# A change to a kernel

A Trainium2 kernel in raw Bass. Each change is traced through the code before it is run; then its result is given, and at the end why.

## The inputs

From the reference program:

~~~python
kernel_name = 'mk_decoder_preln_d1_seqx_r8_eb07d1'
~~~

The reference program's inputs, by name, type and shape:

~~~text
x: float32 [4, 256, 256]
ctx_2048: float32 [4, 512, 256]
mask_1xSxS2_ff0: float32 [1, 256, 512]
L0_attn_W_DKV: float32 [256, 64]
L0_attn_b_DKV: float32 [64]
L0_attn_W_UK: float32 [64, 256]
L0_attn_b_UK: float32 [256]
L0_attn_W_UV: float32 [64, 256]
L0_attn_b_UV: float32 [256]
L0_attn_W_DQ: float32 [256, 64]
L0_attn_b_DQ: float32 [64]
L0_attn_W_UQ: float32 [64, 256]
L0_attn_b_UQ: float32 [256]
L0_attn_W_QR: float32 [64, 64]
L0_attn_b_QR: float32 [64]
L0_attn_W_KR: float32 [256, 64]
L0_attn_b_KR: float32 [64]
L0_xattn_Wq: float32 [256, 2048]
L0_xattn_bq: float32 [2048]
L0_xattn_Wk: float32 [256, 512]
L0_xattn_bk: float32 [512]
L0_xattn_Wv: float32 [256, 512]
L0_xattn_bv: float32 [512]
L0_xattn_Wo: float32 [2048, 256]
L0_xattn_qn_w: float32 [128]
L0_xattn_kn_w: float32 [128]
L0_ffn_gate_w: float32 [15, 256]
L0_ffn_w1: float32 [15, 176, 256]
L0_ffn_w2: float32 [15, 256, 176]
L0_ffn_w3: float32 [15, 176, 256]
L0_ffn_sw1: float32 [176, 256]
L0_ffn_sw2: float32 [256, 176]
L0_ffn_sw3: float32 [176, 256]
~~~

## The kernel

This version passes the check below. Parts that the changes do not touch are left out, as marked.

~~~python
from contextlib import ExitStack
import numpy as np
import concourse.bass as bass
from concourse import mybir
F32 = mybir.dt.float32
F32R = mybir.dt.float32r
ALU = mybir.AluOpType
ACT = mybir.ActivationFunctionType
X = mybir.AxisListType.X
P = 128
B, T, D = 4, 256, 256
NT = B * T // P
TB = T // P
C = D // P
LN_EPS = 1e-5
NH, DC = 16, 64
DH, DR = D // NH, DC // NH
DQ = DH + DR
HW = 64
KS = 3 * DQ
KM = KS + 2
VW = 32
NP = NH // 2
SA_SCALE = float(DQ) ** -0.5
SE, XH, KV, HD = 512, 16, 4, 128
KT_ = SE // P
GR = XH // KV
GW = GR * HD
RMS_EPS = 1e-6
XSCALE = float(HD) ** -0.5
NE, INTER = 15, 176
IH = INTER // 2
EW = 16
XG = 4
NSLOT = (2 * B * T - NE) // P + NE
FINITE_LOW = -3.0e38
def xattn_tasks():
    tasks = {}
    def put(slot, *task):
        tasks.setdefault(slot, []).append(task)
    for b in range(B):
        lead = 8 * (4 * b - 2) if b else -19
        own = 8 * (4 * b - 1) if b else -10
        put(lead + 0, "LNV", b)
        put(lead + 0, "CT", b, 0)
        put(lead + 2, "CT", b, 1)
        put(lead + 2, "LNW", b)
        put(lead + 3, "XT", b)
        for kt in range(KT_):
            put(own - 3 + kt, "KP", b, kt)
            put(own - 1 + kt, "SS", "K", b, kt)
            put(own + 1 + kt, "VP", b, kt)
        put(own + 2, "VE", "K", b)
        put(own + 3, "NW", "K", b)
    for n in range(B * KV):
        own = 8 * (n - 1) if n else -10
        for qt in range(TB):
            put(own - 1 + 2 * qt, "QP", n, qt)
            put(own + 1 + 2 * qt, "SS", "Q", n, qt)
        put(own + 3, "VE", "Q", n)
        put(own + 4, "NW", "Q", n)
        put(own + (4 if n % KV else 5), "KT", n)
        for qt in range(TB):
            put(own + 5 + qt, "QT", n, qt)
        put(own + 6, "VS", n)
    return tasks
EVACUATED = ("CT", "XT", "KP", "VP", "QP", "KT", "QT")
def layer(nc, x, ctx_in, mask, W_DKV, b_DKV, W_UK, b_UK, W_UV, b_UV, W_DQ, b_DQ, W_UQ, b_UQ, W_QR, b_QR,
          W_KR, b_KR, Wq, bq, Wk, bk, Wv, bv, Wo, qn_w, kn_w, gate_wT, w13T, w2T, rope_cs, out):
    es = ExitStack()
    with es:
        def sb(name, shape, dt=F32, stack=es):
            return stack.enter_context(nc.sbuf_tensor(name, shape, dt))
        def sem(name):
            return es.enter_context(nc.semaphore(name))
        ps = [es.enter_context(nc.psum_tensor(f"bank{i}", [P, 512], F32)) for i in range(8)]
        xs = sb("xs", [P, NT, D])
        ident = sb("ident", [P, P])
        OFF_K, OFF_V, OFF_Q, W_COLS = 0, C * KV * HD, 2 * C * KV * HD, 2 * C * KV * HD + C * XH * HD
        Wkvq = [sb(f"Wkvq{i}", [P, W_COLS], F32R) for i in "hl"]
        bias_hl = sb("bias_hl", [98, 2, 512], F32R)
# ... lines 82 to 86 left out
        lnv = sb("lnv", [P, 16])
        r0 = sb("r0", [P, 16])
        nwt = sb("nwt", [P, 16])
        rln = sb("rln", [P, NT])
        upper = sb("upper", [P, P])
        onesf = sb("onesf", [P, P])
        iota_e = sb("iota_e", [P, EW])
        iota_t = sb("iota_t", [P, NT])
        iota_j = sb("iota_j", [P, 32])
        esA = ExitStack()
        es.enter_context(esA)
        w1 = sb("w1", [P, C, 192], F32, esA)
        w2kv = sb("w2kv", [DC, 2 * D], F32, esA)
        w2q = sb("w2q", [P, D + DC], F32, esA)
        b1 = sb("b1", [P, 192], F32, esA)
        b2 = sb("b2", [P, 832], F32, esA)
        cs = sb("cs", [P, TB, 2, 4], F32, esA)
        xn = sb("xn", [P, 2, D], F32, esA)
        xnT = sb("xnT", [P, 2, C, P], F32, esA)
        c1 = sb("c1", [P, 2, 128], F32, esA)
        rr = sb("rr", [P, 3, 2, DC], F32, esA)
        cT = sb("cT", [P, 2, P], F32, esA)
        cat = sb("cat", [P, 2, 2, NH, DQ], F32, esA)
        rp1 = sb("rp1", [P, 2 * NH, DR], F32, esA)
        rp2 = sb("rp2", [P, 2 * NH, DR], F32, esA)
        qks = sb("qks", [P, 2, 2, NH, HW], F32R, esA)
        wraw = sb("wraw", [P, 2, 512], F32, esA)
        braw = sb("braw", [6, 512], F32, esA)
        bsp = [sb(f"bsp{i}", [6, 512], F32R, esA) for i in "hl"]
        qkw = sb("qkw", [P, 2], F32, esA)
        zeros = sb("zeros", [P, D], F32, esA)
        qkT = sb("qkT", [P, 2, NP, B * T], F32R, esA)
        va = sb("va", [P, NT, NH, VW], F32, esA)
        oTs = sb("oTs", [P, 2, 2 * T], F32, esA)
        mneg = sb("mneg", [P, 2, TB, NH], F32, esA)
        msp = sb("msp", [P, TB, 2, 2, NP], F32R, esA)
        mT = sb("mT", [32, 2, T], F32R, esA)
# ... lines 124 to 170 left out
        before = sb("before", [P, NT + 1, EW], F32, esF)
# ... lines 172 to 185 left out
        hT = sb("hT", [IH, 2, 2, P], F32, esF)
        ys = sb("ys", [P, 2, D], F32, esF)
        yg = [sb(f"yg{i}", [P, NT, D], F32, esF) for i in range(2)]
        esF.close()
        xg_dram = nc.dram_tensor("rows_by_slot", (NSLOT * P, D), F32, kind="Internal").ap()
        yg_dram = nc.dram_tensor("results_by_slot", (NSLOT * P, D), F32, kind="Internal").ap()
        ld_small, ld_b, ld_mask, ld_ctx, st_out, mrow = [
            sem(n) for n in ("ld_small", "ld_b", "ld_mask", "ld_ctx", "st_out", "mrow_moved")]
        act_self, dve_self, pool_self = sem("act_self"), sem("dve_self"), sem("pool_self")
        consts = sem("consts_ready")
        w_read, w_split, b_split, qkw_read = sem("w_chunk_read"), sem("w_split"), sem("b_split"), sem("qkw_read")
        var_ready, r0_ready, rln_ready = sem("var_ready"), sem("r0_ready"), sem("rln_ready")
        xn_ready, xnT_ps, xnT_ready, c_ps, c_ready, cT_ps, cT_ready, kvq_ps, cat_ready = [
            sem(n) for n in ("xn_ready", "xnT_ps", "xnT_ready", "c_ps", "c_ready", "cT_ps", "cT_ready",
                             "kvq_ps", "cat_ready")]
        kvq_read = sem("kvq_read")
        hi_ready, lo_ready, qk_ps, qkA, qkD = [sem(n) for n in ("hi_ready", "lo_ready", "qk_ps", "qk_by_act", "qk_by_dve")]
        s1_ps, s1_max, m_hi, m_lo, mT_ps, mT_ready = [
            sem(n) for n in ("s1_ps", "s1_max", "m_hi", "m_lo", "mT_ps", "mT_ready")]
        sT_ps, pTs_ready, o_ps, oTs_ready, o_rows, x1_ready = [
            sem(n) for n in ("sT_ps", "pTs_ready", "o_ps", "oTs_ready", "o_rows", "x1_ready")]
        ld_x = [sem(f"ld_x{i}") for i in range(2)]
        m_ps, ctx_hi, ctx_lo, xT_hi, xT_lo = [sem(n) for n in ("m_ps", "ctx_hi", "ctx_lo", "xT_hi", "xT_lo")]
        bias_placed, wo_high, wo_split, w_high = [sem(n) for n in ("bias_placed", "wo_high", "wo_split", "w_high")]
# ... lines 210 to 217 left out
        ld_e, zeroed, zero_src = [sem(n) for n in ("ld_experts", "xg_zeroed", "zero_src")]
# ... lines 219 to 235 left out
            for g in range(KV):
                chunks.append((OFF_Q + XH * HD * c + GW * g, Wq[rows, g * GW:(g + 1) * GW]))
        wo_chunks = [Wo[i * 2 * P:(i + 1) * 2 * P, :].rearrange("(h p) n -> p h n", p=P) for i in range(XH // 2)]
        def stage_slots():
            return range(NT + 4)
        TURN_BANKS = (5, 6, 7, 2)
        M_LAG, P2_LAG, PV_LAG, TURN_LAG = 17, 24, 2, 3
        UNITS = B * NH
        side = {}
        tasks = xattn_tasks()
        FIRST, LAST = min(tasks), 8 * B * KV + 7
        for s in range(FIRST, LAST):
            for task in tasks.get(s, ()):
# ... lines 249 to 259 left out
        def released(task):
            kind, *a = task
            if kind in ("KP", "QP"):
                return raw_ready, norm_unit[(kind[0], *a)] + 1
            return {"CT": lambda b, c: (ctx_lo, C * b + c + 1), "XT": lambda b: (xT_lo, b + 1),
                    "VP": lambda b, kt: (v_ready, KT_ * b + kt + 1), "KT": lambda n: (kT_lo, n + 1),
                    "QT": lambda n, qt: (qT_lo, TB * n + qt + 1)}[kind](*a)
        def products_of(s):
            return [t for t in tasks.get(s - 1, ()) if t[0] in EVACUATED]
        def other_work(s):
            return [t for t in tasks.get(s, ()) if t[0] not in EVACUATED]
        def side_bank(task):
            return ps[6 + side[task] % 2]
        block = es.enter_context(nc.Block())
        @block.sync
        def _(sp):
            sp.dma_start(xs[:, 0:TB, :], x_dram[:, 0:TB, :]).then_inc(ld_x[0], 16)
            sp.dma_start(xs[:, TB:NT, :], x_dram[:, TB:NT, :]).then_inc(ld_x[1], 16)
            w1_parts = ((0, W_DKV), (DC, W_DQ), (2 * DC, W_KR))
            for off, w in w1_parts:
                sp.dma_start(w1[:, :, off:off + DC], w.rearrange("(c p) n -> p c n", p=P)).then_inc(ld_small, 16)
            for off, v, n in ((0, b_DKV, DC), (DC, b_DQ, DC), (2 * DC, b_KR, DC)):
                sp.dma_start(b1[:, off:off + n], v.rearrange("(a n) -> a n", a=1).to_broadcast([P, n])).then_inc(ld_small, 16)
            sp.dma_start(w2kv[:, 0:D], W_UK).then_inc(ld_small, 16)
            sp.dma_start(w2kv[:, D:2 * D], W_UV).then_inc(ld_small, 16)
            sp.dma_start(w2q[DC:P, 0:D], W_UQ).then_inc(ld_small, 16)
            sp.dma_start(w2q[DC:P, D:D + DC], W_QR).then_inc(ld_small, 16)
            for off, v, n in ((0, b_UK, D), (D, b_UV, D), (2 * D, b_UQ, D), (3 * D, b_QR, DC)):
                sp.dma_start(b2[:, off:off + n], v.rearrange("(a n) -> a n", a=1).to_broadcast([P, n])).then_inc(ld_small, 16)
            sp.dma_start(cs[:], rope_cs).then_inc(ld_small, 16)
            for row, v in ((0, bq), (4, bk), (5, bv)):
                sp.dma_start(braw[row:row + v.shape[0] // 512, :], v.rearrange("(a n) -> a n", n=512)).then_inc(ld_b, 16)
            sp.dma_start(qkw[:, 0:1], qn_w.rearrange("(p a) -> p a", a=1)).then_inc(ld_b, 16)
            sp.dma_start(qkw[:, 1:2], kn_w.rearrange("(p a) -> p a", a=1)).then_inc(ld_b, 16)
            for i, (off, src) in enumerate(chunks):
                if i >= 2:
                    sp.wait_ge(w_split, i - 1)
                if i == 2:
                    sp.wait_ge(b_split, 3)
                    for j in range(6):
                        for part in range(2):
                            row = 32 * (j % 4) + part
                            sp.dma_start(bias_hl[row:row + 1, j // 4, :].bitcast(F32), bsp[part][j:j + 1, :].bitcast(F32)).then_inc(bias_placed, 16)
                sp.dma_start(wraw[:, i % 2, :], src).then_inc(ld_w[i % 2], 16)
            sp.wait_ge(zero_src, 1)
            sp.dma_start(xg_dram.rearrange("(j p) d -> p j d", p=P),
                         zeros[:].unsqueeze(1).to_broadcast([P, NSLOT, D])).then_inc(zeroed, 16)
            sp.wait_ge(s1_ps, 1)
            sp.wait_ge(w_split, len(chunks))
            sp.wait_ge(bias_placed, 16 * 12)
            sp.wait_ge(zeroed, 16)
            for i in range(2):
                sp.dma_start(wraw2[:, i, :].rearrange("p (h n) -> p h n", h=2), wo_chunks[i]).then_inc(ld_wo[i], 16)
            sp.dma_start(craw[:], ctx_in[0].rearrange("(k p) d -> p k d", p=P)).then_inc(ld_ctx, 16)
            sp.dma_start(msk[:], mask.rearrange("a (j p) e -> p (a j) e", p=P)).then_inc(ld_mask, 16)
            for b in range(B):
                if b:
                    sp.wait_ge(mrow, 64 * b)
                sp.wait_ge(mT_ready, b + 1)
                for jj in range(2):
                    for part in range(2):
                        row = jj * 16 + part * 8
                        to = 64 * jj + KS + part
                        sp.dma_start(qkT[to:to + 1, 0, :, b * T:(b + 1) * T].bitcast(F32), mT[row:row + 8, b % 2, :].bitcast(F32)).then_inc(mrow, 16)
            for b in range(1, B):
                sp.wait_ge(m_ps, side[("CT", b - 1, 1)] + 1)
                sp.dma_start(craw[:], ctx_in[b].rearrange("(k p) d -> p k d", p=P)).then_inc(ld_ctx, 16)
            sp.wait_ge(x2_ready, B)
            sp.dma_start(gw[:, :, 0:NE], gate_wT.rearrange("(c p) e -> p c e", p=P)).then_inc(ld_shared, 16)
            sp.dma_start(w13[:, NE, :, :], w13T[NE].rearrange("(c p) n -> p c n", p=P)).then_inc(ld_shared, 16)
            sp.dma_start(w2s[:, NE, :, :], w2T[NE].rearrange("(c p) n -> p c n", p=IH)).then_inc(ld_shared, 16)
            for e in range(0, NE, 5):
                sp.dma_start(w13[:, e:e + 5].rearrange("p e c n -> p (e c) n"),
                             w13T[e:e + 5].rearrange("e (c p) n -> p (e c) n", p=P)).then_inc(ld_e, 16)
                sp.dma_start(w2s[:, e:e + 5].rearrange("p e c n -> p (e c) n"),
                             w2T[e:e + 5].rearrange("e (c p) n -> p (e c) n", p=IH)).then_inc(ld_e, 16)
            xg_rows = xg_dram.rearrange("(j p) d -> p j d", p=P)
            yg_rows = yg_dram.rearrange("(j p) d -> p j d", p=P)
            def load(j, buf):
                sp.dma_start(xg[:, buf:buf + 1, :], xg_rows[:, bass.ds(j, 1), :]).then_inc(xg_ld[buf], 16)
            def store(j, par):
                sp.wait_ge(y_read, j + NT + 1)
                sp.dma_start(yg_rows[:, bass.ds(j, 1), :], ys[:, par:par + 1, :]).then_inc(y_st[par], 16)
# ... lines 343 to 355 left out
            for t in range(NT):
                sp.wait_ge(done, t + 1)
                sp.dma_start(out_dram[:, t, :], xs[:, t, :]).then_inc(st_out, 16)
            sp.wait_ge(st_out, 16 * NT)
        @block.gpsimd
        def _(pool):
            n_self = 0
            def link(ins):
                nonlocal n_self
                n_self += 1
                ins.then_inc(pool_self, 1)
                pool.wait_ge(pool_self, n_self)
            link(pool.memset(ident[:], 0.0))
            link(pool.memset(qks[:].bitcast(F32), 0.0))
            link(pool.memset(va[:], 0.0))
            pool.memset(va[:, :, :, DH:DH + 1], 1.0).then_inc(consts, 1)
            pool.affine_select(out=ident[:], in_=ident[:], compare_op=ALU.not_equal, fill=1.0, base=0,
                               pattern=[[-1, P]], channel_multiplier=1).then_inc(consts, 1)
            pool.memset(qks[:, :, 1, :, KS:KM].bitcast(F32), 1.0).then_inc(consts, 1)
            pool.memset(ones2[:].bitcast(F32), 1.0).then_inc(consts, 1)
            pool.memset(zeros[:], 0.0).then_inc(zero_src, 1)
            pool.memset(onesf[:], 1.0).then_inc(pool_self, 1)
            link(pool.memset(upper[:], 1.0))
            n_self += 1
            pool.wait_ge(pool_self, n_self)
            pool.affine_select(out=upper[:], in_=upper[:], compare_op=ALU.is_gt, fill=0.0, base=0, pattern=[[1, P]],
                               channel_multiplier=-1).then_inc(consts, 1)
            pool.iota(iota_e[:], pattern=[[1, EW]], base=0, channel_multiplier=0,
                      allow_small_or_imprecise_dtypes=True).then_inc(consts, 1)
            pool.iota(iota_t[:], pattern=[[P, NT]], base=0, channel_multiplier=0,
                      allow_small_or_imprecise_dtypes=True).then_inc(consts, 1)
            pool.iota(iota_j[:], pattern=[[1, 32]], base=0, channel_multiplier=0,
                      allow_small_or_imprecise_dtypes=True).then_inc(consts, 1)
            pool.wait_ge(ld_b, 16 * 5)
            link(pool.tensor_tensor(wqk[:], qkw[:, 0:1], qkw[:, 1:2], ALU.mult))
            pool.tensor_scalar(wqk[:], wqk[:], XSCALE, None, ALU.mult).then_inc(b_split, 1)
            pool.tensor_copy(bsp[0][:], braw[:]).then_inc(b_split, 1)
            pool.wait_ge(b_split, 2)
            pool.tensor_tensor(bsp[1][:], braw[:], bsp[0][:].bitcast(F32), ALU.subtract).then_inc(b_split, 1)
            def split_weights(i):
                off, _ = chunks[i]
                pool.wait_ge(w_high, i + 1)
                pool.tensor_tensor(Wkvq[1][:, off:off + 512], wraw[:, i % 2, :], Wkvq[0][:, off:off + 512].bitcast(F32),
                                   ALU.subtract).then_inc(w_split, 1)
# ... lines 400 to 408 left out
            def square(u, raw):
                pool.wait_ge(raw_ready, u + 1)
                if u >= 2:
                    pool.wait_ge(ss_ready, u - 1)
                pool.tensor_tensor(sq[:, u % 2, :], raw, raw, ALU.mult).then_inc(sq_ready, 1)
# ... lines 414 to 417 left out
            for s in range(FIRST, LAST):
                for kind, *a in products_of(s) + other_work(s):
# ... lines 420 to 423 left out
                    if kind == "NW":
# ... lines 425 to 427 left out
                        v = raw[:].rearrange("p k (g d) -> p (k g) d", d=HD)
                        pool.tensor_tensor(v, v, r[:].unsqueeze(2).to_broadcast([P, 4 * tiles, HD]), ALU.mult).then_inc(normed, 1)
                    if kind == "VS":
                        n, = a
# ... lines 432 to 436 left out
                        pool.tensor_tensor(vS[1][:, n % 2], src, vS[0][:, n % 2].bitcast(F32), ALU.subtract).then_inc(v_split, 1)
            pool.wait_ge(zeroed, 16)
            pool.wait_ge(xn3_ready, NT)
            pool.wait_ge(slots_ready, 1)
# ... lines 441 to 444 left out
            for par in range(2):
                pool.wait_ge(y_st[par], 16 * (NSLOT // 2))
            for t in range(NT):
                for k in range(2):
# ... lines 449 to 452 left out
        def _(act):
            n_self = 0
            def link(ins):
                nonlocal n_self
                n_self += 1
                ins.then_inc(act_self, 1)
                act.wait_ge(act_self, n_self)
            def rsqrt_guess(n, ready, at, done):
                act.wait_ge(ready, at)
                link(nc.scalar.activation(lnv[:, 0:n], ve[:, 0:n], ACT.Ln))
                nc.scalar.activation(r0[:, 0:n], lnv[:, 0:n], ACT.Exp, scale=-0.5).then_inc(done, 1)
            act.preload_act_table_set("natural_log_exp_and_others")
            rsqrt_guess(TB, var_ready, 1, r0_ready)
            rsqrt_guess(NT - TB, var_ready, 2, r0_ready)
            for k in stage_slots():
                t = k - 2
                if 0 <= t < NT:
                    act.wait_ge(cT_ps, t + 1)
                    if t >= 2:
                        act.wait_ge(kvq_ps, t - 1)
# ... lines 473 to 480 left out
                if 0 <= t < NT:
# ... lines 482 to 487 left out
                    act.copy(dst[:, 0:NH, DQ:2 * DQ], src[:, 0:NH, :])
                    act.copy(dst[:, NH:2 * NH, 2 * DQ:KS], src[:, NH:2 * NH, :]).then_inc(hi_ready, 1)
                t = k - 4
                if 0 <= t < NT:
                    for g in range(2):
                        act.wait_ge(qk_ps, 4 * t + g + 1)
                        act.copy(qkT[:, 0, 4 * g:4 * g + 4, t * P:(t + 1) * P],
                                 ps[TURN_BANKS[g]][:].rearrange("p (a n) -> p a n", a=4)).then_inc(qkA, 1)
                off, _ = chunks[k]
                act.wait_ge(ld_w[k % 2], 16 * (k // 2 + 1))
                act.copy(Wkvq[0][:, off:off + 512], wraw[:, k % 2, :]).then_inc(w_high, 1)
            for u in range(UNITS + P2_LAG + PV_LAG + 2):
                i = (u - P2_LAG) // 4
                if u % 4 == 0 and 0 <= i < len(wo_chunks):
                    if 1 <= i < len(wo_chunks) - 1:
                        act.wait_ge(wo_split, i)
                        act.dma_start(wraw2[:, (i + 1) % 2, :].rearrange("p (h n) -> p h n", h=2),
                                      wo_chunks[i + 1]).then_inc(ld_wo[(i + 1) % 2], 16)
                    act.wait_ge(ld_wo[i % 2], 16 * (i // 2 + 1))
                    act.copy(WoS[0][:, 2 * i:2 * i + 2, :].rearrange("p h n -> p (h n)"),
                             wraw2[:, i % 2, :]).then_inc(wo_high, 1)
                b = (u - M_LAG + 1) // NH
                if u >= M_LAG - 1 and (u - M_LAG + 1) % NH == 0 and b < B:
                    act.wait_ge(s1_max, NH * (b + 1))
                    if b:
# ... lines 513 to 515 left out
                    if b >= 2:
                        act.wait_ge(mrow, 64 * (b - 1))
                    act.copy(mT[:, b % 2, :], ps[(17 * b + 16) % 2][0:32, 0:T]).then_inc(mT_ready, 1)
                v = u - P2_LAG
# ... lines 520 to 532 left out
            for s in range(FIRST, LAST):
# ... lines 534 to 586 left out
                if 0 <= s < 8 * B * KV:
                    act.wait_ge(S_masked, s + 1)
                    nc.scalar.activation(pb[:, s % 3, :], pb[:, s % 3, :], ACT.Exp, bias=nmax[:, s % 3:s % 3 + 1], scale=-1.0,
                                         accum_out=psm[:, s % 3:s % 3 + 1]).then_inc(exp_done, 1)
                for kind, *a in other_work(s):
                    if kind == "LNV":
                        rsqrt_guess(TB, var_ready, 3 + a[0], r0_ready)
                    if kind == "VE":
                        n = norm_chain[tuple(a)]
                        rsqrt_guess(16 if a[0] == "K" else 8, rk_var, n + 1, rk_r0)
            rsqrt_guess(NT, var_ready, 3 + B, r0_ready)
            for u in range(4):
                act.wait_ge(x3_ps, u + 1)
                act.copy(xn3T[:, u // 2, (u % 2) * 512:(u % 2 + 1) * 512], ps[u][:]).then_inc(x3_T, 1)
            act.wait_ge(lgm_ready, 1)
            nc.scalar.activation(lge[:], lg[:], ACT.Exp).then_inc(lge_ready, 1)
            def silu(i, par):
                act.wait_ge(up_ps, i + 1)
                nc.scalar.activation(sg[:, par, :], ps[2 + par][:, 0:INTER], ACT.Silu).then_inc(sg_ready, 1)
            def turn_rows(j, par):
                act.wait_ge(xg_ps, j + 1)
                act.copy(xgT[:, par].rearrange("p c n -> p (c n)"), ps[par][:, 0:D]).then_inc(xgT_ready, 1)
# ... lines 609 to 616 left out
            with act.Fori(0, NSLOT // 2 - 1) as k:
                for par in range(2):
# ... lines 619 to 621 left out
                    turn_rows(j + 1, par)
            act.wait_ge(hh_ready, NT + NSLOT - 2)
            silu(NT + NSLOT - 1, 1)
        @block.vector
        def _(dve):
            n_self = 0
            def link(ins):
                nonlocal n_self
                n_self += 1
                ins.then_inc(dve_self, 1)
                dve.wait_ge(dve_self, n_self)
            def polish(n, ready, at, r, done):
                dve.wait_ge(ready, at)
                link(dve.tensor_tensor(nwt[:, 0:n], r0[:, 0:n], r0[:, 0:n], ALU.mult))
                link(dve.tensor_tensor(nwt[:, 0:n], nwt[:, 0:n], ve[:, 0:n], ALU.mult))
                link(dve.tensor_scalar(nwt[:, 0:n], nwt[:, 0:n], -0.5, 1.5, ALU.mult, ALU.add))
                dve.tensor_tensor(r, r0[:, 0:n], nwt[:, 0:n], ALU.mult).then_inc(done, 1)
            def row_stats(tiles):
                for i, t in enumerate(tiles):
                    link(dve.bn_stats(stats[:, t % 2, :], xs[:, t, :]))
                    link(dve.bn_aggr(mv[:, t, :], stats[:, t % 2, :]))
                dve.tensor_scalar(ve[:, 0:len(tiles)], mv[:, tiles[0]:tiles[-1] + 1, 1], LN_EPS, None, ALU.add).then_inc(var_ready, 1)
            dve.wait_ge(ld_x[0], 16)
            row_stats(range(TB))
            polish(TB, r0_ready, 1, rln[:, 0:TB], rln_ready)
            dve.wait_ge(ld_x[1], 16)
            row_stats(range(TB, NT))
            polish(NT - TB, r0_ready, 2, rln[:, TB:NT], rln_ready)
            dve.wait_ge(rln_ready, 2)
            for k in stage_slots():
                t = k
                if 0 <= t < NT:
                    if t >= 2:
                        dve.wait_ge(xnT_ps, t - 1)
                    dve.tensor_scalar(xn[:, t % 2, :], xs[:, t, :], mv[:, t, 0:1], rln[:, t:t + 1], ALU.subtract,
                                      ALU.mult).then_inc(xn_ready, 1)
                t = k - 3
                if 0 <= t < NT:
                    dve.wait_ge(kvq_ps, t + 1)
                    if t >= 2:
                        dve.wait_ge(lo_ready, 2 * (t - 1))
                        dve.wait_ge(hi_ready, t - 1)
                    def heads(a):
                        return a.rearrange("p (h d) -> p h d", h=NH)
                    dve.tensor_tensor(cat[:, t % 2, 1, :, 0:DH], heads(ps[3][:, 0:D]), heads(b2[:, 0:D]), ALU.add)
                    if t == 0:
                        dve.wait_ge(consts, 1)
                    dve.tensor_tensor(va[:, t, :, 0:DH], heads(ps[3][:, D:2 * D]), heads(b2[:, D:2 * D]), ALU.add)
                    dve.tensor_tensor(cat[:, t % 2, 0, :, 0:DH], heads(ps[4][:, 0:D]), heads(b2[:, 2 * D:3 * D]), ALU.add)
                    dve.tensor_tensor(rr[:, t % 3, 0, :], ps[4][:, D:D + DC], b2[:, 3 * D:3 * D + DC],
                                      ALU.add).then_inc(kvq_read, 1)
                    dve.wait_ge(kvq_read, t + 1)
                    dve.wait_ge(c_ready, t + 1)
                    rin = rr[:, t % 3].rearrange("p a (h d) -> p (a h) d", d=DR)
                    cos4 = cs[:, t % TB, 0:1, :].to_broadcast([P, 2 * NH, DR])
                    sin4 = cs[:, t % TB, 1:2, :].to_broadcast([P, 2 * NH, DR])
                    dve.tensor_tensor(rp1[:], rin, cos4, ALU.mult)
                    link(dve.tensor_tensor(rp2[:], rin, sin4, ALU.mult))
                    co = cat[:, t % 2].rearrange("p a h d -> p (a h) d")
                    dve.tensor_tensor(co[:, :, DH:DH + 2], rp1[:, :, 0:DR:2], rp1[:, :, 1:DR:2], ALU.subtract)
                    dve.tensor_tensor(co[:, :, DH + 2:DQ], rp2[:, :, 0:DR:2], rp2[:, :, 1:DR:2], ALU.add).then_inc(cat_ready, 1)
                t = k - 1
                if 0 <= t < NT:
                    if t == 0:
                        dve.wait_ge(ld_small, 16 * 15)
                    dve.wait_ge(c_ps, t + 1)
                    if t >= 2:
                        dve.wait_ge(cT_ps, t - 1)
                    dve.tensor_tensor(rr[:, t % 3, 1, :], ps[1][:, 128:192], b1[:, 128:192], ALU.add)
                    dve.tensor_tensor(c1[:, t % 2, :], ps[1][:, 0:128], b1[:, 0:128], ALU.add).then_inc(c_ready, 1)
                t = k - 4
                if 0 <= t < NT:
                    for g in range(2, 4):
                        dve.wait_ge(qk_ps, 4 * t + g + 1)
                        dve.tensor_copy(qkT[:, 1, 4 * (g - 2):4 * (g - 2) + 4, t * P:(t + 1) * P],
                                        ps[TURN_BANKS[g]][:].rearrange("p (a n) -> p a n", a=4)).then_inc(qkD, 1)
            for u in range(UNITS + P2_LAG + PV_LAG + TURN_LAG + 1):
                if u < UNITS:
                    b, h = u // NH, u % NH
                    dve.wait_ge(s1_ps, u + 1)
                    if h == 0 and b >= 2:
                        dve.wait_ge(m_lo, b - 1)
                    dve.tensor_reduce(mneg[:, b % 2, :, h:h + 1], ps[(17 * b + h) % 2][:].rearrange("p (q k) -> p q k", q=TB),
                                      X, ALU.max, negate=True).then_inc(s1_max, 1)
                b = (u - M_LAG + 1) // NH
                if u >= M_LAG - 1 and (u - M_LAG + 1) % NH == 0 and b < B:
                    dve.wait_ge(m_hi, b + 1)
                    dve.tensor_tensor(msp[:, :, :, 1, :], mneg[:, b % 2].rearrange("p q (a j) -> p q j a", j=2),
# ... lines 710 to 721 left out
            dve.wait_ge(w_split, len(chunks))
            dve.wait_ge(bias_placed, 16 * 12)
            for s in range(FIRST, LAST):
                if s >= 5 and s % 2 == 1 and (s - 5) // 2 < B * XH:
# ... lines 726 to 728 left out
                if 0 <= s < 8 * B * KV:
                    dve.wait_ge(S_ps, s + 1)
                    if s == 0:
                        dve.wait_ge(ld_mask, 16)
                    if s >= 3:
                        dve.wait_ge(pT_ps, s - 2)
# ... lines 735 to 766 left out
                if 0 <= s - 2 < 8 * B * KV:
# ... lines 768 to 770 left out
                    dve.tensor_tensor(pT[1][:, (i // 2) % 2, :, cols], ps[2 + i % 2][:].rearrange("p (k n) -> p k n", k=KT_),
                                      pT[0][:, (i // 2) % 2, :, cols].bitcast(F32), ALU.subtract).then_inc(pT_lo, 1)
                if s >= 6 and s % 2 == 0 and (s - 6) // 2 < B * XH and ((s - 6) // 2) % XH == XH - 1:
                    h = (s - 6) // 2
                    b = h // XH
                    dve.wait_ge(wo_ps, h + 1)
                    dve.tensor_tensor(xs[:, TB * b:TB * b + TB, :], ps[5][:].rearrange("p (q d) -> p q d", q=TB),
                                      xs[:, TB * b:TB * b + TB, :], ALU.add).then_inc(x2_ready, 1)
                for kind, *a in other_work(s):
                    if kind == "LNV":
                        row_stats(range(TB * a[0], TB * a[0] + TB))
                    if kind == "LNW":
                        b, = a
                        polish(TB, r0_ready, 3 + b, rln[:, TB * b:TB * b + TB], rln_ready)
                        dve.wait_ge(rln_ready, 3 + b)
                        if b:
                            dve.wait_ge(m_ps, side[("XT", b - 1)] + 1)
                        for q in range(TB):
                            t = TB * b + q
                            dve.tensor_scalar(xnD[:, q, :], xs[:, t, :], mv[:, t, 0:1], rln[:, t:t + 1], ALU.subtract,
                                              ALU.mult).then_inc(xnD_ready, 1)
                    if kind == "SS":
# ... lines 793 to 803 left out
                    if kind == "NW":
                        n = norm_chain[tuple(a)]
                        r = rK if a[0] == "K" else rQ
                        polish(16 if a[0] == "K" else 8, rk_r0, n + 1, r[:], rk_ready)
            dve.wait_ge(x2_ready, B)
            row_stats(range(NT))
            polish(NT, r0_ready, 3 + B, rln[:], rln_ready)
            dve.wait_ge(rln_ready, 3 + B)
            for t in range(NT):
                dve.tensor_scalar(xn3[:, t, :], xs[:, t, :], mv[:, t, 0:1], rln[:, t:t + 1], ALU.subtract,
                                  ALU.mult).then_inc(xn3_ready, 1)
            def by_row(a):
                return a.unsqueeze(2).to_broadcast([P, NT, EW])
            experts = iota_e[:].unsqueeze(1).to_broadcast([P, NT, EW])
            def pick(k):
                link(dve.tensor_reduce(top[k][:], lg[:], X, ALU.max))
                link(dve.tensor_tensor(eq[:], lg[:], by_row(top[k][:]), ALU.is_equal))
                link(dve.scalar_tensor_tensor(eq[:], eq[:], -float(EW), experts, ALU.mult, ALU.add))
                link(dve.tensor_reduce(first_e[:], eq[:], X, ALU.min))
                link(dve.tensor_tensor(oh[k][:], eq[:], by_row(first_e[:]), ALU.is_equal))
            dve.wait_ge(consts, 8)
            link(dve.memset(lg[:, :, NE:EW], FINITE_LOW))
            dve.wait_ge(gate_ps, 1)
# ... lines 827 to 867 left out
            def product(i, par):
                dve.wait_ge(sg_ready, i + 1)
                dve.tensor_tensor(hh[:, par, :], ps[2 + par][:, INTER:2 * INTER], sg[:, par, :], ALU.mult).then_inc(hh_ready, 1)
            def turn_hidden(i, par):
                dve.wait_ge(h_ps, i + 1)
                dve.tensor_copy(hT[:, par].rearrange("p c n -> p (c n)"), ps[4 + par][0:IH, 0:2 * P]).then_inc(hT_ready, 1)
            def add_shared(t):
                dve.wait_ge(y_ps, t + 1)
                dve.tensor_tensor(xs[:, t, :], ps[6 + t % 2][:, 0:D], xs[:, t, :], ALU.add).then_inc(y_read, 1)
            def keep_result(j, par, stored):
                if stored is not None:
                    dve.wait_ge(y_st[par], stored)
                dve.wait_ge(y_ps, j + NT + 1)
                dve.tensor_copy(ys[:, par, :], ps[6 + par][:, 0:D]).then_inc(y_read, 1)
# ... lines 882 to 888 left out
            def two_tiles(k, stored):
                for par in range(2):
                    j = 2 * k + par + 1
                    dve.wait_ge(h_ps, j + (NT - 1))
                    product(j + NT, 1 - par)
                    keep_result(j - 1, par, stored)
                    turn_hidden(j + NT, 1 - par)
# ... lines 896 to 910 left out
        def _(pe):
            def split_product(o, lhs, rhs, first, last):
                for i, (a, b) in enumerate(((0, 0), (0, 1), (1, 0))):
                    ins = pe.matmul(o, lhs[a], rhs[b], start=first and i == 0, stop=last and i == 2, skip_group_check=True)
                return ins
            def add_bias(bank, j):
                rows = slice(32 * (j % 4), 32 * (j % 4) + 2)
                return pe.matmul(bank[:], ones2[rows, :], bias_hl[rows, j // 4, :], start=False, stop=True, skip_group_check=True)
            pe.wait_ge(consts, 4)
            for k in stage_slots():
                t = k - 3
                if 0 <= t < NT:
                    pe.wait_ge(cT_ready, t + 1)
                    if t:
                        pe.wait_ge(kvq_read, t)
                    pe.matmul(ps[3][:], cT[0:DC, t % 2, :], w2kv[:], start=True, stop=True)
                    pe.matmul(ps[4][:, 0:D + DC], cT[DC:P, t % 2, :], w2q[DC:P, :], start=True, stop=True).then_inc(kvq_ps, 1)
                t = k - 1
                if 0 <= t < NT:
                    pe.wait_ge(xnT_ready, t + 1)
                    if t == 0:
                        pe.wait_ge(ld_small, 16 * 15)
                    if t:
                        pe.wait_ge(c_ready, t)
                    for c in range(C):
                        ins = pe.matmul(ps[1][:, 0:192], xnT[:, t % 2, c, :], w1[:, c, :], start=c == 0, stop=c == C - 1)
                    ins.then_inc(c_ps, 1)
                t = k
# ... lines 939 to 946 left out
                if 0 <= t < NT:
                    pe.wait_ge(c_ready, t + 1)
                    if t:
                        pe.wait_ge(cT_ready, t)
                    pe.transpose(ps[0][:, D:D + P], c1[:, t % 2, :], ident[:]).then_inc(cT_ps, 1)
                t = k - 4
                if 0 <= t < NT:
# ... lines 954 to 964 left out
            for u in range(UNITS + P2_LAG + PV_LAG + TURN_LAG):
# ... lines 966 to 986 left out
                if 0 <= v < UNITS:
                    b, h = v // NH, v % NH
                    lo = HW * (h % 2)
                    if h == 0:
                        pe.wait_ge(mrow, 64 * (b + 1))
                    if v >= 2:
                        pe.wait_ge(pTs_ready, v - 1)
# ... lines 994 to 1022 left out
            pe.wait_ge(w_split, len(chunks))
            pe.wait_ge(bias_placed, 16 * 12)
            STEPS = 8 * B * KV
            for s in range(FIRST, LAST):
# ... lines 1027 to 1065 left out
                for task in tasks.get(s, ()):
# ... lines 1067 to 1073 left out
                    if kind == "CT":
                        b, c = a
                        pe.wait_ge(ld_ctx, 16 * (b + 1))
                        for kt in range(KT_):
                            ins = pe.transpose(bank[:, kt * P:(kt + 1) * P], craw[:, kt, c * P:(c + 1) * P], ident[:])
# ... lines 1079 to 1127 left out
            def up(i, par, lhs, e):
                for c in range(C):
                    ins = pe.matmul(ps[2 + par][:, 0:2 * INTER], lhs[c], w13[:, e, c, :], start=c == 0, stop=c == C - 1)
                ins.then_inc(up_ps, 1)
            def turn_hidden(i, par):
                pe.wait_ge(hh_ready, i + 1)
                for c in range(2):
                    ins = pe.transpose(ps[4 + par][0:IH, c * P:(c + 1) * P], hh[:, par, c * IH:(c + 1) * IH], ident[:])
                ins.then_inc(h_ps, 1)
            def down(i, par, e):
                pe.wait_ge(hT_ready, i + 1)
                for c in range(2):
                    ins = pe.matmul(ps[6 + par][:, 0:D], hT[:, par, c, :], w2s[:, e, c, :], start=c == 0, stop=c == 1)
                ins.then_inc(y_ps, 1)
            def turn_rows(j, par, buf, ld):
                pe.wait_ge(xg_ld[buf], ld)
                for c in range(C):
                    ins = pe.transpose(ps[par][:, c * P:(c + 1) * P], xg[:, buf, c * P:(c + 1) * P], ident[:])
                ins.then_inc(xg_ps, 1)
# ... lines 1147 to 1161 left out
            def experts_of(k):
                word = pe.value_load(expi[0:1, bass.ds(k, 1)], min_val=0, max_val=EW ** (XG + 1) - 1)
                return [word // EW ** i % EW for i in range(XG + 1)]
# ... lines 1165 to 1198 left out
_INS = ["x", "ctx_2048", "mask_1xSxS2_ff0"] + ["L0_attn_" + n for n in (
    "W_DKV", "b_DKV", "W_UK", "b_UK", "W_UV", "b_UV", "W_DQ", "b_DQ", "W_UQ", "b_UQ", "W_QR", "b_QR", "W_KR", "b_KR")] + [
    "L0_xattn_" + n for n in ("Wq", "bq", "Wk", "bk", "Wv", "bv", "Wo", "qn_w", "kn_w")]
def rope_table():
    f32 = np.float32
    freqs = f32(10000.0) ** (-(np.arange(0, DR, 2, dtype=f32) / f32(DR)))
    theta = np.arange(T, dtype=f32)[:, None] * freqs[None, :]
    cos, sin = np.cos(theta), np.sin(theta)
    rows = np.stack([np.stack([cos, sin], -1).reshape(T, DR), np.stack([sin, cos], -1).reshape(T, DR)], 1)
    return np.ascontiguousarray(rows.reshape(TB, P, 2, DR).transpose(1, 0, 2, 3).astype(f32))
def kernel(**inputs):
# ... lines 1210 to 1213 left out
    def give(name, a):
        arrays[name] = a
        args.append(nc.dram_tensor(name, a.shape, mybir.dt.from_np(a.dtype), kind="ExternalInput").ap())
# ... lines 1217 to 1220 left out
    w1, w3, w2 = (np.concatenate([f[n], f["s" + n][None]]) for n in ("w1", "w3", "w2"))
# ... lines 1222 to 1224 left out
    args.append(nc.dram_tensor("out_0", (B, T, D), F32, kind="ExternalOutput").ap())
# ... lines 1226 to 1229 left out
~~~

## The check

Each version is built for the chip and then run in the instruction-level simulator with its race detector on. The run must end, and the outputs must be finite and agree with the reference within bounds. A version can fail by a data race, a semaphore race, a deadlock, NaN or inf, wrong values, a read of memory that it has not written, or a refusal by the build. The simulator fills memory that was never written with NaN and refuses most reads of bytes that still belong to an earlier tile.

## Change 1, to the kernel above

~~~diff
--- before.py
+++ after.py
@@ -11,6 +11,7 @@
 B, T, D = 4, 256, 256
 NT = B * T // P
 TB = T // P
+LN1_SETS = NT // TB
 C = D // P
 LN_EPS = 1e-5
 NH, DC = 16, 64
@@ -90,6 +91,7 @@
         rln = sb("rln", [P, NT])
         upper = sb("upper", [P, P])
         onesf = sb("onesf", [P, P])
+        zeros = sb("zeros", [P, D])
         iota_e = sb("iota_e", [P, EW])
         iota_t = sb("iota_t", [P, NT])
         iota_j = sb("iota_j", [P, 32])
@@ -114,7 +116,6 @@
         braw = sb("braw", [6, 512], F32, esA)
         bsp = [sb(f"bsp{i}", [6, 512], F32R, esA) for i in "hl"]
         qkw = sb("qkw", [P, 2], F32, esA)
-        zeros = sb("zeros", [P, D], F32, esA)
         qkT = sb("qkT", [P, 2, NP, B * T], F32R, esA)
         va = sb("va", [P, NT, NH, VW], F32, esA)
         oTs = sb("oTs", [P, 2, 2 * T], F32, esA)
@@ -189,8 +190,8 @@
         esF.close()
         xg_dram = nc.dram_tensor("rows_by_slot", (NSLOT * P, D), F32, kind="Internal").ap()
         yg_dram = nc.dram_tensor("results_by_slot", (NSLOT * P, D), F32, kind="Internal").ap()
-        ld_small, ld_b, ld_mask, ld_ctx, st_out, mrow = [
-            sem(n) for n in ("ld_small", "ld_b", "ld_mask", "ld_ctx", "st_out", "mrow_moved")]
+        ld_small, ld_down, ld_b, ld_mask, ld_ctx, st_out, mrow = [
+            sem(n) for n in ("ld_small", "ld_down", "ld_b", "ld_mask", "ld_ctx", "st_out", "mrow_moved")]
         act_self, dve_self, pool_self = sem("act_self"), sem("dve_self"), sem("pool_self")
         consts = sem("consts_ready")
         w_read, w_split, b_split, qkw_read = sem("w_chunk_read"), sem("w_split"), sem("b_split"), sem("qkw_read")
@@ -239,7 +240,7 @@
         def stage_slots():
             return range(NT + 4)
         TURN_BANKS = (5, 6, 7, 2)
-        M_LAG, P2_LAG, PV_LAG, TURN_LAG = 17, 24, 2, 3
+        M_LAG, P2_LAG, PV_LAG, TURN_LAG = 17, 21, 2, 3
         UNITS = B * NH
         side = {}
         tasks = xattn_tasks()
@@ -274,19 +275,11 @@
         @block.sync
         def _(sp):
             sp.dma_start(xs[:, 0:TB, :], x_dram[:, 0:TB, :]).then_inc(ld_x[0], 16)
+            for off, w in ((0, W_DKV), (DC, W_DQ), (2 * DC, W_KR)):
+                sp.dma_start(w1[:, :, off:off + DC], w.rearrange("(c p) n -> p c n", p=P)).then_inc(ld_down, 16)
+            for off, v, n in ((0, b_DKV, DC), (DC, b_DQ, DC), (2 * DC, b_KR, DC)):
+                sp.dma_start(b1[:, off:off + n], v.rearrange("(a n) -> a n", a=1).to_broadcast([P, n])).then_inc(ld_down, 16)
             sp.dma_start(xs[:, TB:NT, :], x_dram[:, TB:NT, :]).then_inc(ld_x[1], 16)
-            w1_parts = ((0, W_DKV), (DC, W_DQ), (2 * DC, W_KR))
-            for off, w in w1_parts:
-                sp.dma_start(w1[:, :, off:off + DC], w.rearrange("(c p) n -> p c n", p=P)).then_inc(ld_small, 16)
-            for off, v, n in ((0, b_DKV, DC), (DC, b_DQ, DC), (2 * DC, b_KR, DC)):
-                sp.dma_start(b1[:, off:off + n], v.rearrange("(a n) -> a n", a=1).to_broadcast([P, n])).then_inc(ld_small, 16)
-            sp.dma_start(w2kv[:, 0:D], W_UK).then_inc(ld_small, 16)
-            sp.dma_start(w2kv[:, D:2 * D], W_UV).then_inc(ld_small, 16)
-            sp.dma_start(w2q[DC:P, 0:D], W_UQ).then_inc(ld_small, 16)
-            sp.dma_start(w2q[DC:P, D:D + DC], W_QR).then_inc(ld_small, 16)
-            for off, v, n in ((0, b_UK, D), (D, b_UV, D), (2 * D, b_UQ, D), (3 * D, b_QR, DC)):
-                sp.dma_start(b2[:, off:off + n], v.rearrange("(a n) -> a n", a=1).to_broadcast([P, n])).then_inc(ld_small, 16)
-            sp.dma_start(cs[:], rope_cs).then_inc(ld_small, 16)
             for row, v in ((0, bq), (4, bk), (5, bv)):
                 sp.dma_start(braw[row:row + v.shape[0] // 512, :], v.rearrange("(a n) -> a n", n=512)).then_inc(ld_b, 16)
             sp.dma_start(qkw[:, 0:1], qn_w.rearrange("(p a) -> p a", a=1)).then_inc(ld_b, 16)
@@ -294,20 +287,15 @@
             for i, (off, src) in enumerate(chunks):
                 if i >= 2:
                     sp.wait_ge(w_split, i - 1)
-                if i == 2:
-                    sp.wait_ge(b_split, 3)
-                    for j in range(6):
-                        for part in range(2):
-                            row = 32 * (j % 4) + part
-                            sp.dma_start(bias_hl[row:row + 1, j // 4, :].bitcast(F32), bsp[part][j:j + 1, :].bitcast(F32)).then_inc(bias_placed, 16)
                 sp.dma_start(wraw[:, i % 2, :], src).then_inc(ld_w[i % 2], 16)
-            sp.wait_ge(zero_src, 1)
-            sp.dma_start(xg_dram.rearrange("(j p) d -> p j d", p=P),
-                         zeros[:].unsqueeze(1).to_broadcast([P, NSLOT, D])).then_inc(zeroed, 16)
+            sp.wait_ge(b_split, 3)
+            for j in range(6):
+                for part in range(2):
+                    row = 32 * (j % 4) + part
+                    sp.dma_start(bias_hl[row:row + 1, j // 4, :].bitcast(F32), bsp[part][j:j + 1, :].bitcast(F32)).then_inc(bias_placed, 16)
             sp.wait_ge(s1_ps, 1)
             sp.wait_ge(w_split, len(chunks))
             sp.wait_ge(bias_placed, 16 * 12)
-            sp.wait_ge(zeroed, 16)
             for i in range(2):
                 sp.dma_start(wraw2[:, i, :].rearrange("p (h n) -> p h n", h=2), wo_chunks[i]).then_inc(ld_wo[i], 16)
             sp.dma_start(craw[:], ctx_in[0].rearrange("(k p) d -> p k d", p=P)).then_inc(ld_ctx, 16)
@@ -324,6 +312,10 @@
             for b in range(1, B):
                 sp.wait_ge(m_ps, side[("CT", b - 1, 1)] + 1)
                 sp.dma_start(craw[:], ctx_in[b].rearrange("(k p) d -> p k d", p=P)).then_inc(ld_ctx, 16)
+                if b == 1:
+                    sp.wait_ge(zero_src, 1)
+                    sp.dma_start(xg_dram.rearrange("(j p) d -> p j d", p=P),
+                                 zeros[:].unsqueeze(1).to_broadcast([P, NSLOT, D])).then_inc(zeroed, 16)
             sp.wait_ge(x2_ready, B)
             sp.dma_start(gw[:, :, 0:NE], gate_wT.rearrange("(c p) e -> p c e", p=P)).then_inc(ld_shared, 16)
             sp.dma_start(w13[:, NE, :, :], w13T[NE].rearrange("(c p) n -> p c n", p=P)).then_inc(ld_shared, 16)
@@ -366,12 +358,12 @@
                 ins.then_inc(pool_self, 1)
                 pool.wait_ge(pool_self, n_self)
             link(pool.memset(ident[:], 0.0))
+            pool.affine_select(out=ident[:], in_=ident[:], compare_op=ALU.not_equal, fill=1.0, base=0,
+                               pattern=[[-1, P]], channel_multiplier=1).then_inc(consts, 1)
             link(pool.memset(qks[:].bitcast(F32), 0.0))
+            pool.memset(qks[:, :, 1, :, KS:KM].bitcast(F32), 1.0).then_inc(consts, 1)
             link(pool.memset(va[:], 0.0))
             pool.memset(va[:, :, :, DH:DH + 1], 1.0).then_inc(consts, 1)
-            pool.affine_select(out=ident[:], in_=ident[:], compare_op=ALU.not_equal, fill=1.0, base=0,
-                               pattern=[[-1, P]], channel_multiplier=1).then_inc(consts, 1)
-            pool.memset(qks[:, :, 1, :, KS:KM].bitcast(F32), 1.0).then_inc(consts, 1)
             pool.memset(ones2[:].bitcast(F32), 1.0).then_inc(consts, 1)
             pool.memset(zeros[:], 0.0).then_inc(zero_src, 1)
             pool.memset(onesf[:], 1.0).then_inc(pool_self, 1)
@@ -462,8 +454,14 @@
                 link(nc.scalar.activation(lnv[:, 0:n], ve[:, 0:n], ACT.Ln))
                 nc.scalar.activation(r0[:, 0:n], lnv[:, 0:n], ACT.Exp, scale=-0.5).then_inc(done, 1)
             act.preload_act_table_set("natural_log_exp_and_others")
+            act.dma_start(w2kv[:, 0:D], W_UK).then_inc(ld_small, 16)
+            act.dma_start(w2kv[:, D:2 * D], W_UV).then_inc(ld_small, 16)
+            act.dma_start(w2q[DC:P, 0:D], W_UQ).then_inc(ld_small, 16)
+            act.dma_start(w2q[DC:P, D:D + DC], W_QR).then_inc(ld_small, 16)
+            for off, v, n in ((0, b_UK, D), (D, b_UV, D), (2 * D, b_UQ, D), (3 * D, b_QR, DC)):
+                act.dma_start(b2[:, off:off + n], v.rearrange("(a n) -> a n", a=1).to_broadcast([P, n])).then_inc(ld_small, 16)
+            act.dma_start(cs[:], rope_cs).then_inc(ld_small, 16)
             rsqrt_guess(TB, var_ready, 1, r0_ready)
-            rsqrt_guess(NT - TB, var_ready, 2, r0_ready)
             for k in stage_slots():
                 t = k - 2
                 if 0 <= t < NT:
@@ -496,6 +494,8 @@
                 off, _ = chunks[k]
                 act.wait_ge(ld_w[k % 2], 16 * (k // 2 + 1))
                 act.copy(Wkvq[0][:, off:off + 512], wraw[:, k % 2, :]).then_inc(w_high, 1)
+                if k % TB == 0 and k // TB + 1 < LN1_SETS:
+                    rsqrt_guess(TB, var_ready, k // TB + 2, r0_ready)
             for u in range(UNITS + P2_LAG + PV_LAG + 2):
                 i = (u - P2_LAG) // 4
                 if u % 4 == 0 and 0 <= i < len(wo_chunks):
@@ -590,11 +590,11 @@
                                          accum_out=psm[:, s % 3:s % 3 + 1]).then_inc(exp_done, 1)
                 for kind, *a in other_work(s):
                     if kind == "LNV":
-                        rsqrt_guess(TB, var_ready, 3 + a[0], r0_ready)
+                        rsqrt_guess(TB, var_ready, LN1_SETS + 1 + a[0], r0_ready)
                     if kind == "VE":
                         n = norm_chain[tuple(a)]
                         rsqrt_guess(16 if a[0] == "K" else 8, rk_var, n + 1, rk_r0)
-            rsqrt_guess(NT, var_ready, 3 + B, r0_ready)
+            rsqrt_guess(NT, var_ready, LN1_SETS + 1 + B, r0_ready)
             for u in range(4):
                 act.wait_ge(x3_ps, u + 1)
                 act.copy(xn3T[:, u // 2, (u % 2) * 512:(u % 2 + 1) * 512], ps[u][:]).then_inc(x3_T, 1)
@@ -644,13 +644,10 @@
             dve.wait_ge(ld_x[0], 16)
             row_stats(range(TB))
             polish(TB, r0_ready, 1, rln[:, 0:TB], rln_ready)
-            dve.wait_ge(ld_x[1], 16)
-            row_stats(range(TB, NT))
-            polish(NT - TB, r0_ready, 2, rln[:, TB:NT], rln_ready)
-            dve.wait_ge(rln_ready, 2)
             for k in stage_slots():
                 t = k
                 if 0 <= t < NT:
+                    dve.wait_ge(rln_ready, t // TB + 1)
                     if t >= 2:
                         dve.wait_ge(xnT_ps, t - 1)
                     dve.tensor_scalar(xn[:, t % 2, :], xs[:, t, :], mv[:, t, 0:1], rln[:, t:t + 1], ALU.subtract,
@@ -665,7 +662,8 @@
                         return a.rearrange("p (h d) -> p h d", h=NH)
                     dve.tensor_tensor(cat[:, t % 2, 1, :, 0:DH], heads(ps[3][:, 0:D]), heads(b2[:, 0:D]), ALU.add)
                     if t == 0:
-                        dve.wait_ge(consts, 1)
+                        dve.wait_ge(consts, 4)
+                        dve.wait_ge(ld_small, 16 * 9)
                     dve.tensor_tensor(va[:, t, :, 0:DH], heads(ps[3][:, D:2 * D]), heads(b2[:, D:2 * D]), ALU.add)
                     dve.tensor_tensor(cat[:, t % 2, 0, :, 0:DH], heads(ps[4][:, 0:D]), heads(b2[:, 2 * D:3 * D]), ALU.add)
                     dve.tensor_tensor(rr[:, t % 3, 0, :], ps[4][:, D:D + DC], b2[:, 3 * D:3 * D + DC],
@@ -683,7 +681,7 @@
                 t = k - 1
                 if 0 <= t < NT:
                     if t == 0:
-                        dve.wait_ge(ld_small, 16 * 15)
+                        dve.wait_ge(ld_down, 16 * 6)
                     dve.wait_ge(c_ps, t + 1)
                     if t >= 2:
                         dve.wait_ge(cT_ps, t - 1)
@@ -695,6 +693,12 @@
                         dve.wait_ge(qk_ps, 4 * t + g + 1)
                         dve.tensor_copy(qkT[:, 1, 4 * (g - 2):4 * (g - 2) + 4, t * P:(t + 1) * P],
                                         ps[TURN_BANKS[g]][:].rearrange("p (a n) -> p a n", a=4)).then_inc(qkD, 1)
+                if k % TB == 0 and k // TB + 1 < LN1_SETS:
+                    if k == 0:
+                        dve.wait_ge(ld_x[1], 16)
+                    first = k + TB
+                    row_stats(range(first, first + TB))
+                    polish(TB, r0_ready, k // TB + 2, rln[:, first:first + TB], rln_ready)
             for u in range(UNITS + P2_LAG + PV_LAG + TURN_LAG + 1):
                 if u < UNITS:
                     b, h = u // NH, u % NH
@@ -781,8 +785,8 @@
                         row_stats(range(TB * a[0], TB * a[0] + TB))
                     if kind == "LNW":
                         b, = a
-                        polish(TB, r0_ready, 3 + b, rln[:, TB * b:TB * b + TB], rln_ready)
-                        dve.wait_ge(rln_ready, 3 + b)
+                        polish(TB, r0_ready, LN1_SETS + 1 + b, rln[:, TB * b:TB * b + TB], rln_ready)
+                        dve.wait_ge(rln_ready, LN1_SETS + 1 + b)
                         if b:
                             dve.wait_ge(m_ps, side[("XT", b - 1)] + 1)
                         for q in range(TB):
@@ -807,8 +811,8 @@
                         polish(16 if a[0] == "K" else 8, rk_r0, n + 1, r[:], rk_ready)
             dve.wait_ge(x2_ready, B)
             row_stats(range(NT))
-            polish(NT, r0_ready, 3 + B, rln[:], rln_ready)
-            dve.wait_ge(rln_ready, 3 + B)
+            polish(NT, r0_ready, LN1_SETS + 1 + B, rln[:], rln_ready)
+            dve.wait_ge(rln_ready, LN1_SETS + 1 + B)
             for t in range(NT):
                 dve.tensor_scalar(xn3[:, t, :], xs[:, t, :], mv[:, t, 0:1], rln[:, t:t + 1], ALU.subtract,
                                   ALU.mult).then_inc(xn3_ready, 1)
@@ -916,11 +920,14 @@
             def add_bias(bank, j):
                 rows = slice(32 * (j % 4), 32 * (j % 4) + 2)
                 return pe.matmul(bank[:], ones2[rows, :], bias_hl[rows, j // 4, :], start=False, stop=True, skip_group_check=True)
-            pe.wait_ge(consts, 4)
+            pe.wait_ge(consts, 1)
             for k in stage_slots():
                 t = k - 3
                 if 0 <= t < NT:
                     pe.wait_ge(cT_ready, t + 1)
+                    if t == 0:
+                        pe.wait_ge(ld_small, 16 * 9)
+                        pe.wait_ge(consts, 4)
                     if t:
                         pe.wait_ge(kvq_read, t)
                     pe.matmul(ps[3][:], cT[0:DC, t % 2, :], w2kv[:], start=True, stop=True)
@@ -929,7 +936,7 @@
                 if 0 <= t < NT:
                     pe.wait_ge(xnT_ready, t + 1)
                     if t == 0:
-                        pe.wait_ge(ld_small, 16 * 15)
+                        pe.wait_ge(ld_down, 16 * 6)
                     if t:
                         pe.wait_ge(c_ready, t)
                     for c in range(C):
~~~

### Trace

**Step 1, the hunks in order.**
- `LN1_SETS = NT // TB` = 8 // 2 = 4.
- `zeros` (1 KiB per partition) moves from stack `esA` to `es`.
- New semaphore `ld_down`.
- `P2_LAG` goes from 24 to 21.
- SP: the six `w1`/`b1` loads count on `ld_down` and go before the second `xs` load. The nine `w2kv`, `w2q`, `b2`, `cs` loads leave SP. The `bias_hl` placement follows the chunk loop. The zero fill of `xg_dram` goes after the second context load, and `sp.wait_ge(zeroed, 16)` is removed.
- Pool: the order of `consts` increments becomes ident, qks, va, ones2.
- ACT: issues the nine loads on `ld_small`; later `rsqrt_guess` calls go inside the stage loop.
- DVE: row statistics for sets 1 to 3 go inside the stage loop; waits on `rln_ready`, `consts`, `ld_small`, `ld_down` change; later counts use `LN1_SETS + 1`.
- PE: `consts` 1 first, `consts` 4 and `ld_small` at t = 0 of the kvq stage, `ld_down` for the c stage.

**Step 2, load counts.** `ld_down` receives 3 + 3 DMAs, so 96; both waits are `16 * 6`. `ld_small` receives 2 + 2 + 4 + 1 = 9, so 144; both waits are `16 * 9`. These are full totals, so no partial mix of completions can meet them. The Trainium skill's DMA page says that only the full count shows landed data, and that DMAs from ACT are hardware-generated as from SP; these are plain copies, so ACT may issue them.

**Step 3, is `b2` read before its load?** At t = 0 DVE reads `heads(b2[:, 0:D])` in the first add, and `dve.wait_ge(ld_small, 16 * 9)` comes only after that add. Before the add stands `dve.wait_ge(kvq_ps, t + 1)`. PE increments `kvq_ps` on a matmul issued after its own `pe.wait_ge(ld_small, 16 * 9)`. All nine loads are therefore ordered before `kvq_ps` 1, and that chain closes the question. `b1` is read after `ld_down` 96, and `w1` likewise on PE.

**Step 4, constants.** Pool links the zero memset of `ident`, then `affine_select` gives `consts` 1. The linked memset of `qks` precedes the ones memset (2), the linked memset of `va` precedes its ones (3), and `ones2` gives 4. All increments come from one in-order queue. Each of the eight cores finishes its share of one instruction before the next, so a later instruction cannot complete on all cores before an earlier one. Value 1 therefore means ident, which is all that the transposes ahead of PE's wait for `consts` 4 need of the constants. DVE waits for 4 before writing `va`, and `cat_ready` follows, so an ACT write of `qks` after `cat_ready` follows the memsets too. `affine_select` does not touch `pool_self`, so link counts are unchanged; `consts` still ends at 8.

**Step 5, statistics loop by hand.** Before the loop: `var_ready` 1, `r0_ready` 1, `rln_ready` 1.
- k = 0: DVE waits `rln_ready` 1, writes xn for tile 0, then `ld_x[1]`, stats of tiles 2, 3, polish at `r0_ready` 2, giving `rln_ready` 2.
- k = 2: waits `rln_ready` 2; tiles 4, 5; 3.
- k = 4: waits 3; tiles 6, 7; 4.
- k = 6: 6 // 2 + 1 = 4, not below 4, so nothing more. The wait is 4, satisfied.

ACT uses the same condition, with `var_ready` 2, 3, 4. Later, batch b raises `var_ready` to 4 + b + 1, which is `LN1_SETS + 1 + b`; the final one is 9 = `LN1_SETS + 1 + B`. The three semaphores agree on the printed lines.

**Step 6, shared scratch `ve`, `r0`, `nwt`, `lnv`.** Could the next set overwrite `ve` while ACT still reads it? `polish` waits `r0_ready`, incremented by an Exp issued after the linked Ln, so that read is done; polish's own read of `ve` is linked. Could ACT overwrite `r0` while polish's last multiply reads it? ACT waits the next `var_ready`, which DVE raises after several linked `bn_stats`/`bn_aggr` that follow the multiply on its strict FIFO. The pointer scalars `mv` and `rln` come from a linked instruction and from the `rln_ready` wait respectively.

**Step 7, a cycle in the stage loop?** DVE's end of k needs ACT's end of k. ACT at k = 0 needs chunk 0, loaded without a wait, and stage work fed by xn of tile 0, which DVE issued first. At k = 2 ACT needs cT of tile 0 and chunk 2; SP waits `w_split` 1, fed by `w_high` 1 from k = 0. At k = 4 ACT reads `qk_ps` for tile 0, and for tile 1 whatever `cat_ready` gives; DVE does its kvq, c and qkD work of k = 4 before the new block. Chunk 4 needs `w_split` 3, from chunks 0 to 2. Nothing printed needs DVE's k + 1. Pool's loop (lines 400 to 408) and part of ACT's (473 to 487) are left out.

**Step 8, biases.** The placement now waits `b_split` 3 after chunk 11, and Pool raises that before its splits. SP still waits `bias_placed` 192 before refilling reused space through `wraw2`, and DVE and PE wait 192 before cross attention.

**Step 9, `P2_LAG` 21.** The row maxima of batch 0 are taken by ACT and DVE at u = 16; pass 2 of unit 0 begins at u = 21, where PE waits `mrow` 64. SP sends those four DMAs after `mT_ready` 1, and its earlier waits (`s1_ps`, `w_split`, `bias_placed`) have no need of pass 2. At u = 32 ACT handles batch 1's maxima before its v = 11; PE at u = 32 needs `pTs_ready` 10, which ACT gave by u = 31, so PE can go on to the transposes. PE's exact slot there is left out, but M_LAG is 17 and 17 < 21.
The `Wo` chunks: (24 − 21) // 4 = 0, (28 − 21) // 4 = 1, up to (52 − 21) // 4 = 7; the same slots u = 24 … 52 as before, each once. Loop ends shift with the lag: v = 63 falls at u = 84, inside 64 + 21 + 2 + 3 = 90.

**Step 10, zero fill.** The fill reads `zeros` long after `esA` is reused. Since `zeros` is now in `es`, no later buffer takes its bytes, which also answers the removed `zeroed` wait before `wraw2`. Pool writes it once, before `zero_src`. Pool waits `zeroed` 16 before the scatter, so the fill is ordered before the rows.

**Step 11, layout.** Later stacks start 1 KiB higher, while `qkT` and what follows it keep their addresses. Does an overlay now reach `qkT`? The part of `esA` ahead of it is about 49.5 KB without `zeros`. The declarations of the overlays (lines 124 to 170) are left out, so neither that margin nor the total can be formed.

**Step 12, weighing.** No printed line shows a fault. The riskiest new access is DVE's first read of `b2` ahead of its own wait, closed by PE's `pe.wait_ge(ld_small, 16 * 9)` before `kvq_ps`; next is the late read of `zeros`, closed by its declaration in `es`. The remaining doubt is the hidden overlay layout and the hidden parts of the pass-2 loops. The forecast is a pass.

Verdict before the run: it passes the check (chance of passing: 80 in 100).

### Result

The version passed the check.

## Why change 1 passed

A near version failed with a data race:

~~~text
RaceCondition: Single-core race (core 0)
WRITE(bias_hl) without proper synchronization with prior op WRITE(bias_hl) that updates bias_placed to 16, but this WRITE only waited on bias_placed >= 0. Both are SDMA packets (numbered per (queue, engine) ring, over the whole run, in the order their producers registered them): prior is packets on HWDGE queue of SP (qSPDynamicHW) engines 0,1,2,3,4,5,6,7,8,9,10,11,12,13,14,15 (#14 on engine 0); current is packets on HWDGE queue of SP (qSPDynamicHW) engines 0,1,2,3,4,5,6,7,8,9,10,11,12,13,14,15 (#27 on engine 0): same ring (engine 0), but no packet from #14 up to (not including) #27 carries DMB [cut]
[cut]
~~~

From that version to this one:

~~~diff
--- before.py
+++ after.py
@@ -289,9 +289,9 @@
                     sp.wait_ge(w_split, i - 1)
                 sp.dma_start(wraw[:, i % 2, :], src).then_inc(ld_w[i % 2], 16)
-                sp.wait_ge(b_split, 3)
-                for j in range(6):
-                    for part in range(2):
-                        row = 32 * (j % 4) + part
-                        sp.dma_start(bias_hl[row:row + 1, j // 4, :].bitcast(F32), bsp[part][j:j + 1, :].bitcast(F32)).then_inc(bias_placed, 16)
+            sp.wait_ge(b_split, 3)
+            for j in range(6):
+                for part in range(2):
+                    row = 32 * (j % 4) + part
+                    sp.dma_start(bias_hl[row:row + 1, j // 4, :].bitcast(F32), bsp[part][j:j + 1, :].bitcast(F32)).then_inc(bias_placed, 16)
             sp.wait_ge(s1_ps, 1)
             sp.wait_ge(w_split, len(chunks))
~~~

The place that could most easily break is the moved placement of `bias_hl`. The kernel before the change ran it once, under `if i == 2:`. This version drops that guard, so the indentation of the placement decides how often it runs. It stands after the chunk loop, so it runs once. Its 12 DMAs name 12 different pieces: row `32 * (j % 4) + part`, column block `j // 4`, with j = 0 and 4, or 1 and 5, sharing rows but not blocks. They give `bias_placed` 16 * 12 = 192, the value that SP, DVE and PE wait for.

In the near version the block lies inside the loop. Each chunk then sends all 12 again after one `wraw` load, so the same piece is written again 13 DMAs later, which matches packets #14 and #27. No wait on `bias_placed` lies between, hence "only waited on bias_placed >= 0"; `sp.wait_ge(b_split, 3)` orders the sources, not the two writes. The DMA page gives the rule: one queue does not order the writes of two DMAs to the same bytes, and a wait for the first one's full completion count does. The prior write brings `bias_placed` to 16, so it is the first placement, `j` = 0 and `part` = 0 of the first trip; 13 DMAs later stands the same `j` and `part` of the second trip. Both writes carry the same bytes; no run on a chip is shown.

The trace in hindsight. The forecast was right. Step 8 is nearest: it puts the placement after chunk 11 and closes its readers with `bias_placed` 192. It does not check that each `bias_hl` piece (row and column block) is written only once, which is what the near version breaks. Step 3 soundly closes the early read of `b2`, and step 10 the late read of `zeros`. Step 11 left the overlay layout open, and steps 7 and 9 rested partly on left-out loops; the pass settles these for the simulator only.

To carry over. When a block of DMAs moves out of a guard such as `if i == 2:` to the end of a loop, check by its indentation how often it runs: a repeat writes the same bytes again, and the queue alone does not order the two writes.
